# A change to a kernel

A Trainium2 kernel in raw Bass. Each change is traced through the code before it is run; then its result is given, and at the end why.

## The inputs

From the reference program:

~~~python
kernel_name = 'mk_prb_d1_jaxref_r4_513f70'
~~~

The reference program's inputs, by name, type and shape:

~~~text
L0_attn_x: float32 [1, 2048, 512]
L0_attn_slope_rate: float32 [16, 1, 1]
L0_attn_W_qkvu: float32 [2048, 512]
L0_attn_W_out: float32 [512, 512]
L0_ffn_w_router: float32 [512]
L0_ffn_wq: float32 [512, 2048]
L0_ffn_bq: float32 [2048]
L0_ffn_wk: float32 [512, 1024]
L0_ffn_bk: float32 [1024]
L0_ffn_wv: float32 [512, 1024]
L0_ffn_bv: float32 [1024]
L0_ffn_wo: float32 [2048, 512]
L0_ffn_w_gate: float32 [512, 2048]
L0_ffn_w_up: float32 [512, 2048]
L0_ffn_w_down: float32 [2048, 512]
L0_ffn_ln1_w: float32 [512]
L0_ffn_ln2_w: float32 [512]
~~~

## The kernel

This version passes the check below. Parts that the changes do not touch are left out, as marked.

~~~python
import math
import concourse.bass as bass
from concourse import mybir
from contextlib import ExitStack
P = 128
N_TOK, DM = 2048, 512
NH, DH = 16, 32
NK = DM // P
GROUP = 256
G = N_TOK // GROUP
CH = GROUP // P
N_TILES = N_TOK // P
SEL = N_TOK // 8
# ... lines 14 to 16 left out
PER_SLOT = NPROJ // CH
XT_AHEAD = 4
NX, NXN, NXR, NUO = 4, 4, 3, 3
KB = 1024
def build(nc, x, xT, WT, WoT, s_hid, s_head, w_router, wq, bq, wk, bk, wv, bv, wo, w_gate, w_up,
# ... lines 22 to 33 left out
    with ctx:
# ... lines 35 to 48 left out
        KT, QT, VT, UT = ([at(f"{n}{p}", 80 + 16 * p + 4 * i, [P, CH, DM] if n == "VT" else [P, NK, GROUP]) for p in range(2)]
                          for i, n in enumerate(("KT", "QT", "VT", "UT")))
        raw_w = {q: at(f"raw_{q}", kb, [P, NK, DM]) for q, kb in (("K", 80), ("V", 88), ("Q", 96), ("U", 104))}
# ... lines 52 to 62 left out
        XA = at("XA", 132, [P, 2, NK, P])
# ... lines 64 to 116 left out
        score_all, n_ge, n_gt, n_eq, rank, chosen, place, before = (col(N_TILES) for _ in range(8))
# ... lines 118 to 124 left out
        source = {"K": wide(wk), "V": wide(wv), "Q": wide(wq), "O": tall(wo), "G": wide(w_gate), "U": wide(w_up),
# ... lines 126 to 164 left out
        def ln_tiles(N):
            return [M for M in (2 * N + 7, 2 * N + 8) if NXN <= M < N_TILES]
# ... lines 167 to 182 left out
        def xt_bank(M):
            return B[6] if M == 1 else turn_bank
        def proj_bank(tile):
            return B[{2: 0, 3: 1, 4: 4, 5: 7}.get(tile, 2 + tile % 2)]
        def tiles4(ap):
            return ap.rearrange("p (k m) -> p k m", k=4)
        def chunk(tiles, N):
            return tiles[N // CH % 2][:, :, N % CH * P:(N % CH + 1) * P]
# ... lines 191 to 200 left out
        ln_out, xt_sub, xt_ok = sems("ln_out_0 ln_out_1 ln_out_2 ln_out_3"), *sems("xt_sub xt_ok")
        xa_in, uo_out = (sems(f"{n}_even {n}_odd") for n in ("xa_in", "uo_out"))
# ... lines 203 to 210 left out
        k_w_hi, k_w_lo, q_w_hi, q_w_lo, v_w_hi, v_w_lo = sems("k_w_hi k_w_lo q_w_hi q_w_lo v_w_hi v_w_lo")
        u_w_hi, u_w_lo, o_w_hi, o_w_lo = sems("u_w_hi u_w_lo o_w_hi o_w_lo")
        var_ok, rstd_ok, xn_ok, score_ok, gains_ok = sems("var_ok rstd_ok xn_ok score_ok gains_ok")
        xt_ps, xt_hi, xt_lo, proj_ps, proj_sb = sems("xt_ps xt_hi xt_lo proj_ps proj_sb")
        q_dec, kt_ps, k_dec = sems("q_dec kt_ps k_dec")
        s_ps, masked, inter_ps, kv_ps, pv_ps = sems("s_ps masked inter_ps kv_ps pv_ps")
        state_dk, state_ok, uo_ok, sq_ok, sum_sq, rms_ps, ms_ok, r_ok = sems(
            "state_dk state_ok uo_ok sq_ok sum_sq rms_ps ms_ok r_ok")
        uo_hi, uo_lo, out_ps, base_ok, final_ok = sems("uo_hi uo_lo out_ps base_ok final_ok")
        turned_ps, turned_ok, compared, tied, counted = sems("turned_ps turned_ok compared tied counted")
        rank_ok, cnt_ps, oh_ok, idx_ps, idx_ok, pick_read = sems("rank_ok cnt_ps oh_ok idx_ps idx_ok pick_read")
        dve_chain, pool_chain, state_zero = sems("dve_chain pool_chain state_zero")
        fw_hi, fw_lo = sems("fw_hi fw_lo")
        var_s_ok, r_s_ok, hs_ok, ht_ps, tab_ps = sems("var_s_ok r_s_ok hs_ok ht_ps tab_ps")
        cs_ok, ht_hi, ht_lo, sel_ok = sems("cs_ok ht_hi ht_lo sel_ok")
        unit_ps, unit_b, rope_ok, value_ok = sems("unit_ps unit_b rope_ok value_ok")
        sc_ps, sm_ok, exp_ok, pn_ok, pt_ps, pt_ok = sems("sc_ps sm_ok exp_ok pn_ok pt_ps pt_ok")
        sum_ok, ot_ps, ot_hi, ot_lo, wo_ps = sems("sum_ok ot_ps ot_hi ot_lo wo_ps")
        gate_exp, gate_ok = sems("gate_exp gate_ok")
        ao_ok, g_ps, u_ps, sg_ok, mt_ok, mt_hi, mt_lo = sems("ao_ok g_ps u_ps sg_ok mt_ok mt_hi mt_lo")
        down_ps, delta_ok = sems("down_ps delta_ok")
        def last_use(b):
            if b < 3:
                return proj_ps, NPROJ * (G - 1) + 2 * (b + 2)
            k, i = order[b - 3][0], int(order[b - 3][1])
            if k in "KVQ":
                return unit_ps, units.index((f"{k}{i}", 1)) + 1
            return {"O": (wo_ps, 4 * i + 4), "G": (g_ps, 2 * i + 2), "U": (u_ps, 2 * i + 2),
                    "D": (down_ps, i + 1)}[k]
        def proj_tiles(N):
            group = N // CH + 1
            return [NPROJ * group + PER_SLOT * (N % CH) + i for i in range(PER_SLOT)] if group < G else []
        def unit_at(N, position):
            return 4 * (N - (N_TILES - CH)) + position if N >= N_TILES - CH else None
        slots_of_chunks = range(-CH, N_TILES)
        block = ctx.enter_context(nc.Block())
        @block.sync
        def _(sp):
            def load_x(M):
                if M >= NX:
                    sp.wait_ge(xn_ok, M - NX + 1)
                sp.dma_start(X[M % NX][:], x_t[M]).then_inc(x_in[M % NX], 16)
            def store_xn(M):
                sp.wait_ge(xn_ok, M + 1)
                sp.dma_start(xn_t[M], XN[M % NXN][:]).then_inc(xn_out[M % NXN], 16)
            def store_ln(M):
# ... lines 257 to 266 stand in the diff
                for part, src in enumerate((park_h, park_l)):
                    sp.dma_start(uo_all[N, part], src[:, N % 2].bitcast(f32).rearrange("p k m -> p (k m)"))\
                        .then_inc(uo_out[N % 2], 16)
            def load_uo(N):
                if N == 0:
                    sp.wait_ge(xt_lo, N_TILES)
                elif N == 1:
                    sp.wait_ge(ht_ps, 2), sp.wait_ge(sel_ok, NS)
                elif N == 2:
                    sp.wait_ge(state_ok, N_TILES - 1)
                else:
                    sp.wait_ge(out_ps, N - NUO + 1)
                sp.wait_ge(uo_out[N % 2], 32 * (N // 2 + 1))
                for part, dst in enumerate((uoh, uol)):
                    sp.dma_start(dst[N % NUO][:].bitcast(f32).rearrange("p k m -> p (k m)"), uo_all[N, part])\
                        .then_inc(ur_in[N % NUO], 16)
            def load_x_again(N):
                if N < 2:
                    sp.wait_ge(tab_ps, 1)
                elif N < NXR:
                    for c in range(2):
                        sp.wait_ge(uo_out[c], 32 * N_TILES // 2)
                else:
                    sp.wait_ge(stored[N % NXR], 16 * (N // NXR))
                sp.dma_start(XR[N % NXR][:], x_t[N]).then_inc(xr_in[N % NXR], 16)
            def store(N):
                sp.wait_ge(final_ok, N + 1)
                sp.dma_start(out_t[N], XR[N % NXR][:]).then_inc(stored[N % NXR], 16)
            def load_block(b):
                k = order[b]
                if b == 0:
                    sp.wait_ge(idx_ps, 1)
                elif b < 3:
                    sp.wait_ge(proj_ps, NPROJ * (G - 1) + 2)
                else:
                    sp.wait_ge(fw_lo, b - 2)
                sp.dma_start(raw[b % 3][:], source[k[0]](int(k[1]))).then_inc(raw_in[b % 3], 16)
            load_x(0)
            sp.dma_start(shead, s_head.partition_broadcast(P)).then_inc(shead_in, 16)
            load_x(1)
            sp.dma_start(shid, s_hid).then_inc(shid_in, 16)
            for k in range(NK):
                sp.dma_start(raw_w["K"][:, k, :], WT_v[:, k, DM:2 * DM]).then_inc(w_raw_k[k], 16)
            load_x(2)
            for k in range(NK):
                sp.dma_start(raw_w["Q"][:, k, :], WT_v[:, k, 0:DM]).then_inc(w_raw_q[k], 16)
            load_x(3)
            sp.dma_start(raw_w["V"][:], WT_v[:, :, 2 * DM:3 * DM]).then_inc(w_raw["V"], 16)
# ... lines 315 to 320 stand in the diff
            load_x(NXN + 2)
            sp.dma_start(raw_out[:], WoT_v).then_inc(out_w_in, 16)
            for N in slots_of_chunks:
                if N == -1:
                    load_turned(N + XT_AHEAD + 1)
                for M in ln_tiles(N):
                    if M + 3 < N_TILES:
                        load_x(M + 3)
                    store_ln(M)
                for M in ln_tiles(N):
                    store_xn(M)
                if NXN < N + XT_AHEAD + 1 < N_TILES:
                    load_turned(N + XT_AHEAD + 1)
                if N == RANK - 1:
                    sp.wait_ge(turned_ok, 1)
                    sp.dma_start(scores_t, score_rows[:]).then_inc(score_out, 16)
                    sp.wait_ge(score_out, 16), sp.wait_ge(xn_ok, N_TILES)
                    for s in range(NXN):
                        sp.wait_ge(xn_out[s], 16 * (N_TILES // NXN))
                    sp.dma_start(s_bc[:], scores.partition_broadcast(P)).then_inc(sbc_in, 16)
                if N == RANK + 2:
                    for dst, src in ((bqkv[:, 0:FKV], bk), (bqkv[:, FKV:FKV + FH], bq), (bqkv[:, FKV + FH:], bv),
                                     (ln12[:, 0, :], ln1), (ln12[:, 1, :], ln2)):
                        sp.dma_start(dst, src).then_inc(part_in, 16)
                if N >= 1:
                    store_uo(N - 1)
                if N == N_TILES - 4:
                    load_block(0)
                    load_block(1)
                    load_block(2)
                if N == N_TILES - 3:
                    load_block(3)
                if N == N_TILES - 2:
                    load_block(4)
                    load_uo(0)
                    load_uo(1)
                    load_x_again(0)
                    load_x_again(1)
                if N == N_TILES - 1:
                    load_block(5)
                    load_block(6)
            load_block(7)
            load_uo(2)
            store_uo(N_TILES - 1)
            for h in range(STEPS):
                if h in out_at:
                    n = out_at[h]
                    load_uo(n + NUO)
                    store(n)
                    load_x_again(n + 2)
                    if h == out_steps[-1]:
                        load_x_again(n + 3)
                if h in load_at:
                    load_block(block_of[load_at[h]])
            for b in range(block_of["D0"] + 1, len(order)):
                load_block(b)
                if b == block_of["D0"] + 1:
                    for N in late_outs:
                        store(N)
            for c in range(NXR):
                sp.wait_ge(stored[c], 16 * len(range(c, N_TILES, NXR)))
        @block.scalar
        def _(act):
            def first_weights_hi(q, loaded, done, quarters):
                for k in quarters:
                    act.wait_ge(loaded[k], 16)
                    S.activation(W_SPLIT[q][0][:, k, :], raw_w[q][:, k, :], ACT.Copy).then_inc(done, 1)
            def weights_hi(q, high):
                act.wait_ge(w_raw[q], 16)
                for k in range(NK):
                    S.activation(W_SPLIT[q][0][:, k, :], raw_w[q][:, k, :], ACT.Copy).then_inc(high, 1)
            def out_weights_hi():
# ... lines 393 to 403 stand in the diff
            def evacuate(tile):
                g, i = tile // NPROJ, tile % NPROJ
                name, j = "KQVU"[i // 2], i % 2
                act.wait_ge(proj_ps, tile + 1)
                if j == 0:
                    used = CH * max(g - 1, 0)
                    if name == "K":
                        act.wait_ge(q_w_lo if g else k_w_lo, NK), act.wait_ge(s_ps, used), act.wait_ge(kt_ps, used)
                    if name == "Q":
                        act.wait_ge(q_w_lo, NK), act.wait_ge(s_ps, used), act.wait_ge(q_dec, used)
                    if name == "V":
                        act.wait_ge(u_w_lo if g else v_w_lo, NK), act.wait_ge(pv_ps, used), act.wait_ge(kv_ps, used)
                    if name == "U":
                        act.wait_ge(v_w_lo, NK), act.wait_ge(u_w_lo, NK), act.wait_ge(uo_ok, used)
                if name == "V":
                    dst = VT[g % 2][:, j, :]
                else:
                    dst = {"K": KT, "Q": QT, "U": UT}[name][g % 2][:, 2 * j:2 * j + 2, :].rearrange("p k m -> p (k m)")
                S.activation(dst, proj_bank(tile)[:], ACT.Silu if name in "KQ" else ACT.Copy).then_inc(proj_sb, 1)
            def count_marks(n):
                if n is not None:
                    act.wait_ge(compared, n + 1)
                    S.activation(marks[n % 2][:], marks[n % 2][:], ACT.Copy, accum_out=n_ge[:, n:n + 1])\
                        .then_inc(counted, 1)
            def mean_square(N):
                act.wait_ge(rms_ps, N + 1)
                S.activation(ms_all[:, N:N + 1], rms_bank(N)[:, 0:1], ACT.Identity, bias=eps_rms).then_inc(ms_ok, 1)
            def decay_tables(part):
                act.wait_ge(iota_ok, 3), act.wait_ge(lag_ok, 1), act.wait_ge(shead_in, 16)
                if part == 1:
                    act.wait_ge(shid_in, 16)
                    for k in range(NK):
                        S.activation(QD[:, k, :], ahead[:], ACT.Exp, scale=shid[:, k:k + 1])
                    S.activation(bdec, shid, ACT.Exp, scale=-float(P))
                    S.activation(KD[:].rearrange("p (h d) -> p h d", h=NH), shead.unsqueeze(2).to_broadcast([P, NH, DH]),
                                 ACT.Exp, scale=age).then_inc(decays_ok, 1)
                for h in (range(0, 4), range(4, 8), range(8, NH))[part]:
                    ins = S.activation(DEC[:, by_row(h), :], lag[:], ACT.Exp, scale=shead[:, h:h + 1])
                ins.then_inc(decays_ok, 1)
            def block_hi(b):
                act.wait_ge(raw_in[b % 3], 16 * (b // 3 + 1))
                act.wait_ge(*last_use(b))
                S.activation(halves(b)[0][:], raw[b % 3][:], ACT.Copy).then_inc(fw_hi, 1)
            def hidden_high(n):
                act.wait_ge(part_in, 16 * 5)
# ... lines 449 to 453 left out
                                       scale=ln12[:, n, k:k + 1])
                    if k % 2:
                        ins.then_inc(ht_hi, 1)
            def unit_values(u):
                act.wait_ge(unit_ps, u + 1)
                S.activation(unit_dst(u), job_bank("unit", u)[:], ACT.Copy).then_inc(value_ok, 1)
            def uo_high(N):
                act.wait_ge(uo_ok, N + 1)
                if N >= 2:
                    act.wait_ge(uo_out[N % 2], 32 * (N // 2))
                S.activation(park_h[:, N % 2], uo[:, N % 2], ACT.Copy).then_inc(uo_hi, 1)
            def base(N):
                act.wait_ge(xr_in[N % NXR], 16 * (N // NXR + 1)), act.wait_ge(gains_ok, 1)
                S.activation(XR[N % NXR][:], XR[N % NXR][:], ACT.Identity, scale=gain[:, N:N + 1],
                             bias=shift[:, N:N + 1]).then_inc(base_ok, 1)
            def in_position(N, position, tiles):
                u = unit_at(N, position)
                if tiles:
                    evacuate(tiles[position])
                elif u is not None and units[u][0][0] == "V":
                    unit_values(u)
            act.wait_ge(consts, 1)
            S.activation(table_dump[:, 0:1], eps_rms, ACT.Exp)
            decay_tables(0)
            first_weights_hi("K", w_raw_k, k_w_hi, (0, 1))
            xt_high(0)
            xt_high(1)
            first_weights_hi("K", w_raw_k, k_w_hi, (2, 3))
            first_weights_hi("Q", w_raw_q, q_w_hi, range(NK))
            decay_tables(1)
            weights_hi("V", v_w_hi)
            decay_tables(2)
            S.activation(table_dump[:, 1:2], eps_rms, ACT.Silu)
            for N in slots_of_chunks:
                tiles = proj_tiles(N)
                if N == N_TILES - 3:
                    block_hi(0)
                in_position(N, 0, tiles)
                count_marks(ranked(N, 0))
                in_position(N, 1, tiles)
                if 1 <= N < N_TILES - CH:
                    mean_square(N - 1)
                if N == HIDDEN + 1:
                    hidden_high(0)
                if N == N_TILES - 3:
# ... lines 499 to 510 stand in the diff
                    base(0)
                    base(1)
                if N == 1:
                    out_weights_hi()
                if N >= 0:
                    act.wait_ge(uo_ok, N + 1)
                    act.wait_ge(sum_sq, N)
                    S.activation(sq[:], sums, ACT.Square).then_inc(sq_ok, 1)
                    uo_high(N)
                if N == N_TILES - 1:
                    act.wait_ge(sel_ok, NS)
                    S.activation(gate, sel_score, ACT.Exp, scale=-1.0).then_inc(gate_exp, 1)
                    mean_square(N - 1)
                    block_hi(5)
                count_marks(ranked(N, 2))
                in_position(N, 3, tiles)
                count_marks(ranked(N, 3))
                if N == N_TILES - 3:
                    block_hi(2)
                if N == N_TILES - 2:
                    block_hi(4)
            def normalised(h):
                act.wait_ge(sum_ok, h + 1)
                if h >= 2:
                    act.wait_ge(pt_ps, h - 1)
                for t, cols in ((0, slice(0, P)), (1, slice(P, 3 * P))):
                    ins = S.activation(PN[:, h % 2, cols], PR[:, h % 2, cols], ACT.Copy, scale=pinv[:, h % 2, t:t + 1])
                ins.then_inc(pn_ok, 1)
            for h in range(STEPS):
                p, g = h - PT_AT, h - PV_AT
                if h == 1:
                    block_hi(block_of["Q2"])
                if h < FH:
                    act.wait_ge(sm_ok, h + 1)
                    if h >= 2:
                        act.wait_ge(pn_ok, h - 1)
                    for t, cols in ((0, slice(0, P)), (1, slice(P, 3 * P))):
                        ins = S.activation(PR[:, h % 2, cols], SM[:, h % 2, cols], ACT.Exp, scale=-1.0,
                                           bias=ntop[:, h % 2, t:t + 1], accum_out=psum_[:, h % 2, t:t + 1])
                    ins.then_inc(exp_ok, 1)
                if h == 1:
                    mean_square(N_TILES - 1)
                if 0 <= p < FH:
                    act.wait_ge(pt_ps, p + 1)
                    if p >= 2:
# ... lines 556 to 565 left out
                    if g >= 2:
                        act.wait_ge(wo_ps, g - 1)
                    S.activation(OTh[:, g % 2, :], B[5][:, 0:SEL], ACT.Identity, bias=value_bias(g)).then_inc(ot_hi, 1)
                if h == FH + 1:
                    block_hi(block_of["U0"])
            act.wait_ge(var_s_ok, 2)
            act.wait_ge(gate_ok, 1)
            for t in range(NS):
                ins = S.activation(ao[:, t, :], B[6 + t][:], ACT.Copy, scale=gate[:, t:t + 1])
            ins.then_inc(ao_ok, 1)
            base(late_outs[0])
            base(late_outs[1])
            hidden_high(1)
            block_hi(block_of["G1"])
            base(late_outs[2])
            for j in range(4):
                for p in range(2):
                    m = 2 * j + p
                    act.wait_ge(g_ps, m + 1)
                    if m >= 2:
                        act.wait_ge(mt_ok, m - 1)
                    S.activation(sg[:, m % 2, :], B[m % 2][:], ACT.Silu).then_inc(sg_ok, 1)
                block_hi(block_of[f"G{j}"] + 3) if block_of[f"G{j}"] + 3 < len(order) else None
                for p in range(2):
                    m = 2 * j + p
                    act.wait_ge(mt_ok, m + 1)
                    S.activation(MTh[j][:, 2 * p:2 * p + 2, :].rearrange("p h m -> p (h m)"), staged[:, m % 2, :],
                                 ACT.Copy).then_inc(mt_hi, 1)
                for b in range(block_of[f"G{j}"] + 4, (block_of[f"G{j + 1}"] if j < 3 else len(order)) + 3):
                    if b < len(order):
                        block_hi(b)
        @block.vector
        def _(dve):
            ch = Chain(dve, dve_chain)
            V.memset(minus_half, -0.5)
            V.memset(mean1, 1.0 / DM)
            V.memset(eps_rms, 1e-6).then_inc(consts, 1)
            def ln_stats(M):
                s = M % NX
                dve.wait_ge(x_in[s], 16 * (M // NX + 1))
                ch.link(V.bn_stats(stats[:, s, :], X[s][:]))
                ch.link(V.bn_aggr(mv[:, M, :], stats[:, s, :]))
                V.tensor_scalar(var_eps[:, M:M + 1], mv[:, M, 1:2], 1e-5, None, ALU.add).then_inc(var_ok, 1)
            def ln_norm(M):
                s = M % NX
# ... lines 611 to 617 stand in the diff
                dve.wait_ge(wr_in, 16), dve.wait_ge(xn_ok, M + 1)
                if M:
                    dve.wait_ge(score_ok, M)
                V.tensor_tensor_reduce(out=dump[:], in0=XN[M % NXN][:], in1=wr_b[:], scale=1.0, scalar=0.0, op0=ALU.mult,
                                       op1=ALU.add, accum_out=score_all[:, M:M + 1]).then_inc(score_ok, 1)
            def gains():
                ch.link(V.tensor_tensor(shift, mv[:, :, 0], rstd, ALU.mult))
                V.tensor_scalar(gain, rstd, 1.0, None, ALU.add)
                V.tensor_scalar(shift, shift, -1.0, None, ALU.mult).then_inc(gains_ok, 1)
# ... lines 627 to 641 stand in the diff
                dve.wait_ge(turned_ps, 1)
                V.tensor_copy(score_rows[:], pick_bank[0:N_TILES, 0:P]).then_inc(turned_ok, 1)
            def first_weights_lo(q, high, done, quarters=range(NK)):
                for k in quarters:
                    dve.wait_ge(high, k + 1)
                    V.tensor_tensor(W_SPLIT[q][1][:, k, :], raw_w[q][:, k, :], W_SPLIT[q][0][:, k, :].bitcast(f32),
                                    ALU.subtract).then_inc(done, 1)
            def compare(n):
                if n is None:
                    return
                me = score_all[:, n:n + 1]
                if n == 0:
                    dve.wait_ge(sbc_in, 16), dve.wait_ge(score_ok, N_TILES)
                if n >= 2:
                    dve.wait_ge(counted, n - 1)
                if n:
                    V.tensor_scalar(marks[n % 2][:, 0:n * P], s_bc[:, 0:n * P], me, None, ALU.is_ge)
                V.tensor_scalar(marks[n % 2][:, n * P:], s_bc[:, n * P:], me, None, ALU.is_gt).then_inc(compared, 1)
                V.scalar_tensor_tensor(out=ties[:, n * P:(n + 1) * P], in0=s_bc[:, n * P:(n + 1) * P], scalar=me,
                                       in1=below[:], op0=ALU.is_equal, op1=ALU.mult,
                                       accum_out=n_eq[:, n:n + 1]).then_inc(tied, 1)
            def choose_tokens():
                dve.wait_ge(counted, N_TILES), dve.wait_ge(tied, N_TILES)
                ch.link(V.tensor_tensor(rank, n_ge, n_eq, ALU.add))
                V.tensor_scalar(chosen, rank, float(SEL), None, ALU.is_lt)
                V.tensor_scalar(chosen_b[:], rank, float(SEL), None, ALU.is_lt).then_inc(rank_ok, 1)
            def place_tokens():
                dve.wait_ge(cnt_ps, 1), dve.wait_ge(rank_ok, 1)
                ch.link(V.tensor_copy(n_gt, pick_bank[:, N_TILES:2 * N_TILES]))
                ch.link(V.tensor_tensor_scan(before, n_gt, n_ge, 0.0, ALU.add, ALU.bypass))
                ch.link(V.tensor_tensor(before, before, n_gt, ALU.subtract))
                V.tensor_tensor(place, pick_bank[:, 0:N_TILES], before, ALU.add).then_inc(pick_read, 1)
                ch.link(V.tensor_scalar(n_eq, chosen, -float(N_TOK), float(N_TOK), ALU.mult, ALU.add))
                dve.wait_ge(pick_read, 1)
                ch.link(V.tensor_tensor(place, place, n_eq, ALU.add))
                for n in range(N_TILES):
                    ins = V.tensor_scalar(one_hot[:, n, :], slots[:], place[:, n:n + 1], None, ALU.is_equal)
                ins.then_inc(oh_ok, 1)
            def token_indices():
                dve.wait_ge(idx_ps, 1)
                V.tensor_copy(idx_f, pick_bank[:, 0:2 * NS]).then_inc(pick_read, 1)
                dve.wait_ge(pick_read, 2)
                for t in range(NS):
                    ins = V.scalar_tensor_tensor(out=idx[:, t:t + 1], in0=idx_f[:, 2 * t + 1:2 * t + 2],
                                                 scalar=float(P), in1=idx_f[:, 2 * t:2 * t + 1], op0=ALU.mult,
                                                 op1=ALU.add)
                ins.then_inc(idx_ok, 1)
            def mask(N):
                dve.wait_ge(s_ps, N + 1), dve.wait_ge(pv_ps, N), dve.wait_ge(dec_ok, 1)
                for r in range(4):
                    heads = slice(NK * r, NK * r + NK)
                    V.tensor_tensor(A[:, heads, :], tiles4(score_banks[r][:]), DEC[:, heads, :], ALU.mult)\
# ... lines 694 to 710 left out
            def normed(n, src):
                for t in range(NS):
                    ins = V.tensor_tensor_reduce(out=hs_of[n][:, t, :], in0=src[:, t, :], in1=src[:, t, :], scale=1.0,
# ... lines 714 to 717 left out
                for t in range(NS):
                    ins = V.tensor_scalar(hs_of[n][:, t, :], src[:, t, :], r_s[:, t:t + 1], None, ALU.mult)
# ... lines 720 to 736 left out
            def low_of(dst, src, high, done):
                V.tensor_tensor(dst, src, high.bitcast(f32), ALU.subtract).then_inc(done, 1)
            def stage(u):
                k, p = units[u]
                if k[0] == "V":
                    return
                n = kq_count(u) - 1
                dve.wait_ge(unit_ps, u + 1), dve.wait_ge(cs_ok, 1), dve.wait_ge(part_in, 16 * 5)
                if n:
                    dve.wait_ge(rope_ok, n)
                half = P // 2
                for i in range(2):
                    head = 4 * int(k[1]) + 2 * p + i + (FKV if k[0] == "Q" else 0)
                    src, bias = job_bank("unit", u)[:, i * SEL:(i + 1) * SEL], bqkv[:, head:head + 1]
                    V.scalar_tensor_tensor(out=rope1[:, i, :], in0=src, scalar=bias, in1=CS[:, 0, :], op0=ALU.add,
                                           op1=ALU.mult)
                    for a, b in ((0, half), (half, 0)):
                        ins = V.scalar_tensor_tensor(out=rope2[a:a + half, i, :], in0=src[b:b + half],
                                                     scalar=bias[b:b + half], in1=CS[b:b + half, 1, :], op0=ALU.add,
                                                     op1=ALU.mult)
                ins.then_inc(unit_b, 1)
                if u >= in_chunks:
                    dve.wait_ge(unit_b, n + 1)
                    V.tensor_tensor(unit_dst(u), rope1[:], rope2[:], ALU.add).then_inc(rope_ok, 1)
            def in_position(N, position):
                compare(ranked(N, position))
                u = unit_at(N, position)
                if u is not None:
                    stage(u)
            def uo_low(N):
                dve.wait_ge(uo_hi, N + 1)
                low_of(park_l[:, N % 2], uo[:, N % 2], park_h[:, N % 2], uo_lo)
            def final(N):
                dve.wait_ge(out_ps, N + 1), dve.wait_ge(base_ok, N + 1)
                dve.wait_ge(r_ok, 1 + N // (N_TILES // 2))
                V.scalar_tensor_tensor(out=XR[N % NXR][:], in0=job_bank("out", N)[:], scalar=r_all[:, N:N + 1],
                                       in1=XR[N % NXR][:], op0=ALU.mult, op1=ALU.add).then_inc(final_ok, 1)
            hs_of = (hs, delta)
            dve.wait_ge(iota_ok, 1)
            V.tensor_scalar(lag[:], lag[:], 0.0, None, ALU.min).then_inc(lag_ok, 1)
            for M in range(CH):
                ln_stats(M)
            for M in range(CH):
                ln_norm(M)
            first_weights_lo("K", k_w_hi, k_w_lo, (0,))
            for M in range(CH):
                xt_low(M)
            first_weights_lo("K", k_w_hi, k_w_lo, (1, 2, 3))
            first_weights_lo("Q", q_w_hi, q_w_lo)
            for M in range(CH, NXN):
                ln_stats(M)
# ... lines 788 to 803 stand in the diff
                    squares_summed(N - 1)
                    uo_low(N - 1)
                if N == CHOOSE:
                    choose_tokens()
                if N == HIDDEN:
                    dve.wait_ge(picked, 16 * 2 * NS)
                    normed(0, xsn)
                for M in ln_tiles(N) if N > -CH else []:
                    ln_stats(M)
                if 0 <= N < N_TILES - 2:
                    key_decayed(N)
                in_position(N, 0)
                if N >= N_TILES - CH:
                    squares_summed(N - 1)
                    uo_low(N - 1)
                if NXN <= N + XT_AHEAD < N_TILES:
                    turned_norm(N + XT_AHEAD)
                if N == N_TILES - 2:
                    key_decayed(N)
                for M in ln_tiles(N) if N > -CH else []:
                    router(M - NXN)
                    ln_norm(M)
                if N == RANK - 2:
                    for M in range(N_TILES - NXN, N_TILES):
                        router(M)
                if N == RANK - 1:
                    gains()
                    scores_turned()
                in_position(N, 1)
                if CH + 1 < N + XT_AHEAD < N_TILES:
                    xt_low(N + XT_AHEAD)
                if N == CHOOSE:
                    place_tokens()
                if N < N_TILES - CH:
                    in_position(N, 2)
                if N == HIDDEN + 1:
                    hidden_low(0)
                    rotations()
                if N >= 0:
                    gated(N)
                if 0 <= N < N_TILES - 1:
                    new_state(N)
                if N >= N_TILES - CH:
                    in_position(N, 2)
                if N == HIDDEN + 1:
# ... lines 849 to 921 left out
        def _(pool):
# ... lines 923 to 960 left out
            def q_decayed(N):
                pool.wait_ge(inter_ps, N), pool.wait_ge(decays_ok, 3), pool.wait_ge(proj_sb, NPROJ * (N // CH) + 4)
# ... lines 963 to 967 left out
            def gather():
                pool.wait_ge(idx_ok, 1)
                for t in range(NS):
                    for dst, src in ((xsn[:, t, :], xn_all), (tab[:, t * 2 * FD:(t + 1) * 2 * FD], rope)):
                        Q.indirect_dma_start(out=dst, out_offset=None, in_=src,
# ... lines 973 to 983 left out
            for M in range(CH):
                ln_rstd([M])
            Q.memset(state[:], 0.0).then_inc(state_zero, 1)
            ln_rstd(range(CH, NXN))
# ... lines 988 to 1048 left out
        def _(pe):
# ... lines 1050 to 1054 left out
            def transposed(M):
                pe.wait_ge(masks_ok, 1), pe.wait_ge(xn_ok, M + 1)
                if M >= 2:
                    pe.wait_ge(xt_lo, M)
                for k in range(NK):
                    ins = T.transpose(xt_bank(M)[:, k * P:(k + 1) * P], XN[M][:, k * P:(k + 1) * P], ident[:])
                ins.then_inc(xt_ps, 1)
            def project(tile):
# ... lines 1063 to 1065 left out
                if i == 0 and g:
                    pe.wait_ge(xt_lo, CH * (g + 1))
                if g == 0 and j == 0 and name in "VU":
                    pe.wait_ge(v_w_lo if name == "V" else u_w_lo, NK)
# ... lines 1070 to 1072 left out
                if tile == 0:
                    pe.wait_ge(xt_hi, CH)
                    for n, (w, xt) in enumerate(((w_split[0], xTh), (w_split[0], xTl), (w_split[1], xTh))):
                        for k, half in ((k, half) for k in range(NK) for half in range(2)):
                            if half == 0 and n != 1:
                                pe.wait_ge(k_w_lo if n else k_w_hi, k + 1)
                            if n == 1 and k == half == 0:
                                pe.wait_ge(xt_lo, CH)
# ... lines 1081 to 1103 left out
            def score(N):
                pe.wait_ge(proj_sb, NPROJ * (N // CH) + 6), pe.wait_ge(masked, 4 * N)
# ... lines 1106 to 1132 left out
            def keys_turned(N):
                pe.wait_ge(xt_lo, NXN), pe.wait_ge(state_ok, N)
# ... lines 1135 to 1137 left out
            def attend(N):
                pe.wait_ge(q_dec, N + 1), pe.wait_ge(state_ok, N), pe.wait_ge(state_zero, 1), pe.wait_ge(ms_ok, min(N, N_TILES - 3))
                pe.wait_ge(proj_sb, NPROJ * (N // CH) + 6), pe.wait_ge(masked, 4 * N + 4)
# ... lines 1141 to 1148 left out
                for h in range(NH):
                    c = DH * column_of(h)
                    ins = T.matmul(sum_of(h // 4)[c:c + DH], VT[N // CH % 2][:, N % CH, DH * h:DH * h + DH],
                                   A[:, by_row(h), :], start=False, stop=True, skip_group_check=True)
                ins.then_inc(pv_ps, 1)
            def new_keys_values(N):
                pe.wait_ge(k_dec, N + 1)
                for h in range(NH):
                    j, r = h // 4, h % 4
                    cols = slice(DH * h, DH * h + DH)
                    ins = T.matmul(turn_bank[DH * r:DH * r + DH, j * DH:(j + 1) * DH], kdec[:, cols],
                                   VT[N // CH % 2][:, N % CH, cols], start=True, stop=True)
# ... lines 1161 to 1201 left out
                    u = bank_jobs[n][1]
                    if units[u][0][0] == "V":
                        pe.wait_ge(value_ok, value_count(u))
                    else:
                        pe.wait_ge(unit_b, kq_count(u))
            def pair(bank, b, p):
                high, low = halves(b)
                for i in range(2):
                    cols = slice((2 * p + i) * P, (2 * p + i + 1) * P)
                    for k in range(NK):
                        ins = split_matmuls(bank[:, i * SEL:(i + 1) * SEL], (high[:, k, cols], low[:, k, cols]),
                                            (HTh[:, k, :], HTl[:, k, :]), k == 0, k == NK - 1)
                return ins
            def unit(u):
                k, p = units[u]
                b = block_of[k]
                block_ready(b)
                bank_free(("unit", u))
                bank = job_bank("unit", u)
                if k[0] == "V":
                    high, low = halves(b)
                    for n in range(NK):
                        rows = slice(p * P, (p + 1) * P)
                        ins = split_matmuls(bank[:], (HTh[:, n, rows], HTl[:, n, rows]), (high[:, n, :], low[:, n, :]),
                                            n == 0, n == NK - 1)
                else:
                    ins = pair(bank, b, p)
                ins.then_inc(unit_ps, 1)
            def in_position(N, position):
                tiles, u = proj_tiles(N), unit_at(N, position)
                if tiles:
                    project(tiles[position])
                elif u is not None:
                    if u == 0:
                        pe.wait_ge(ht_hi, NK // 2), pe.wait_ge(ht_lo, NK)
                    unit(u)
            def awake(times):
                pe.wait_ge(masks_ok, 1)
                for n in range(times):
                    T.matmul(B[0][:, 0:P], ident[:], ident[:], start=True, stop=True)
            awake(12)
            transposed(0)
            transposed(1)
            awake(6)
            for N in slots_of_chunks:
# ... lines 1247 to 1257 stand in the diff
                in_position(N, 0)
                if N == INDEX:
                    index_chosen()
                if N < N_TILES - 1:
                    keys_turned(N)
                in_position(N, 1)
                if 1 <= N < N_TILES - CH:
                    rms(N - 1)
                if N == HIDDEN + 1:
                    rotations_turned()
                    hidden_transposed(0)
                if N == RANK - 1:
                    scores_turned()
                if N == CHOOSE:
                    count_chosen()
                if N == N_TILES - 1:
                    attend(N)
                in_position(N, 2)
                if N >= N_TILES - CH:
                    rms(N - 1)
                if N < N_TILES - 1:
                    attend(N)
                    new_keys_values(N)
                in_position(N, 3)
            for h in range(STEPS):
                if h == 0:
                    pe.wait_ge(ms_ok, N_TILES - 1)
                if h < FH:
                    kv = h // (FH // FKV)
                    pe.wait_ge(rope_ok, kq_count(unit_needed(h) - 1)), pe.wait_ge(masked, 4 * N_TILES)
                    if h == 1:
                        pe.wait_ge(uo_ok, N_TILES), pe.wait_ge(sq_ok, N_TILES)
                    if h >= 2:
                        pe.wait_ge(sm_ok, h - 1)
                    for rows, width, at in ((slice(0, P), P, 0), (slice(P, SEL), SEL, P)):
                        ins = T.matmul(B[h % 2][:, at:at + width], QR[h // 4][:, h % 4, rows], KR[:, kv, 0:width],
                                       start=True, stop=True)
                    ins.then_inc(sc_ps, 1)
                if h in unit_of_step:
                    unit(unit_of_step[h])
                if h == 1:
                    rms(N_TILES - 1)
                p = h - PT_AT
                if 0 <= p < FH:
                    pe.wait_ge(pn_ok, p + 1), pe.wait_ge(pt_ok, p), pe.wait_ge(ms_ok, N_TILES)
# ... lines 1303 to 1333 left out
            def gate_up(j):
                for k, done, first in (("G", g_ps, 0), ("U", u_ps, 2)):
                    b = block_of[f"{k}{j}"]
                    block_ready(b)
                    for p in range(2):
# ... lines 1339 to 1341 left out
                        elif k == "U":
# ... lines 1343 to 1401 left out
~~~

## The check

Each version is built for the chip and then run in the instruction-level simulator with its race detector on. The run must end, and the outputs must be finite and agree with the reference within bounds. A version can fail by a data race, a semaphore race, a deadlock, NaN or inf, wrong values, a read of memory that it has not written, or a refusal by the build. The simulator fills memory that was never written with NaN and refuses most reads of bytes that still belong to an earlier tile. The race detector takes semaphore waits and drains, with what follows from them, as order. Queue order serves between TensorE's matmuls and transposes, except in the row-tile case below; on another engine it does not order a compute instruction's write after an earlier compute instruction's read, whatever the distance. It also counts as data races, when nothing orders them, two engines on one PSUM bank and 32-partition quadrant, reads included; two matmuls from different row tiles of one tiling mode into one bank and quadrant; and two Pool instructions in which different Q7 cores both read or both write the same 16 partitions, the cores being counted from each operand's start partition. A wait on an engine's compute instruction covers its earlier compute instructions. Most reads of SBUF or PSUM bytes last written under another tensor's name are refused, padding included.

## Change 1, to the kernel above

~~~diff
--- before.py
+++ after.py
@@ -257,10 +257,10 @@
                 sp.wait_ge(rstd_ok, M + 1)
                 sp.dma_start(ln_all[M].rearrange("(p t) -> p t", t=2), mv[:, M, :]).then_inc(ln_out[M % NXN], 16)
             def load_turned(M):
-                if M >= NXN + 2:
+                if M >= CH + 2:
                     sp.wait_ge(xt_lo, M - 1)
                 sp.dma_start(XA[:, M % 2].rearrange("p k t -> p (k t)"), xT_t[M]).then_inc(xa_in[M % 2], 16)
-                sp.wait_ge(ln_out[M % NXN], 16 * (M // NXN))
+                sp.wait_ge(ln_out[M % NXN], 16 * (M // NXN + (M % NXN >= CH)))
                 sp.dma_start(MR[:, M % 2, :], ln_all[M].partition_broadcast(P)).then_inc(xa_in[M % 2], 16)
             def store_uo(N):
                 sp.wait_ge(uo_lo, N + 1)
@@ -315,6 +315,10 @@
             sp.dma_start(wr_b[:], w_router.partition_broadcast(P)).then_inc(wr_in, 16)
             sp.dma_start(raw_w["U"][:], WT_v[:, :, 3 * DM:4 * DM]).then_inc(w_raw["U"], 16)
             load_x(4)
+            for M in range(CH, NXN):
+                store_ln(M)
+            for M in range(CH, NXN):
+                load_turned(M)
             for M in range(NXN):
                 store_xn(M)
             load_x(NXN + 1)
@@ -393,11 +397,11 @@
                 act.wait_ge(out_w_in, 16)
                 S.activation(Woh[:], raw_out[:], ACT.Copy).then_inc(o_w_hi, 1)
             def xt_high(M):
-                if M < NXN:
+                if M < CH:
                     act.wait_ge(xt_ps, M + 1)
                     src = tiles4(xt_bank(M)[:])
                 else:
-                    act.wait_ge(xt_ok, M - NXN + 1)
+                    act.wait_ge(xt_ok, M - CH + 1)
                     src = XA[:, M % 2]
                 act.wait_ge(proj_ps, NPROJ * max(M // CH - 1, 0))
                 S.activation(xTh[:, M // CH % 2, :, M % CH * P:(M % CH + 1) * P], src, ACT.Copy).then_inc(xt_hi, 1)
@@ -499,12 +503,16 @@
                     block_hi(1)
                 if N == N_TILES - 2:
                     block_hi(3)
-                if N + XT_AHEAD < N_TILES:
+                if NXN <= N + XT_AHEAD < N_TILES:
                     xt_high(N + XT_AHEAD)
                 count_marks(ranked(N, 1))
                 if N == -2:
                     weights_hi("U", u_w_hi)
+                if N == -1:
+                    xt_high(CH)
                 in_position(N, 2, tiles)
+                if N == -1:
+                    xt_high(NXN - 1)
                 if N == N_TILES - 2:
                     mean_square(N - 1)
                 if N == N_TILES - 1:
@@ -611,7 +619,7 @@
                 dve.wait_ge(rstd_ok, M + 1)
                 if M >= NXN:
                     dve.wait_ge(xn_out[M % NXN], 16 * (M // NXN)), dve.wait_ge(score_ok, M - NXN + 1)
-                    dve.wait_ge(xt_ps, min(M - NXN + 1, NXN))
+                    dve.wait_ge(xt_ps, min(M - NXN + 1, CH))
                 V.tensor_scalar(XN[M % NXN][:], X[s][:], mv[:, M, 0:1], rstd[:, M:M + 1], ALU.subtract,
                                 ALU.mult).then_inc(xn_ok, 1)
             def router(M):
@@ -627,15 +635,15 @@
             def xt_low(M):
                 at = slice(M % CH * P, (M % CH + 1) * P)
                 dve.wait_ge(xt_hi, M + 1)
-                src = tiles4(xt_bank(M)[:]) if M < NXN else XA[:, M % 2]
+                src = tiles4(xt_bank(M)[:]) if M < CH else XA[:, M % 2]
                 V.tensor_tensor(xTl[:, M // CH % 2, :, at], src, xTh[:, M // CH % 2, :, at].bitcast(f32),
                                 ALU.subtract).then_inc(xt_lo, 1)
             def turned_norm(M):
-                dve.wait_ge(xa_in[M % 2], 32 * ((M - NXN) // 2 + 1))
+                dve.wait_ge(xa_in[M % 2], 32 * ((M - CH) // 2 + 1))
                 both = MR[:, M % 2, :].rearrange("p (m t) -> p m t", t=2)
                 V.tensor_tensor(XA[:, M % 2], XA[:, M % 2], both[:, :, 0].unsqueeze(1).to_broadcast([P, NK, P]),
                                 ALU.subtract).then_inc(xt_sub, 1)
-                dve.wait_ge(xt_sub, M - NXN + 1)
+                dve.wait_ge(xt_sub, M - CH + 1)
                 V.tensor_tensor(XA[:, M % 2], XA[:, M % 2], both[:, :, 1].unsqueeze(1).to_broadcast([P, NK, P]),
                                 ALU.mult).then_inc(xt_ok, 1)
             def scores_turned():
@@ -788,16 +796,17 @@
             for M in range(CH, NXN):
                 ln_norm(M)
             first_weights_lo("V", v_w_hi, v_w_lo)
+            first_weights_lo("U", u_w_hi, u_w_lo)
+            for M in range(CH, NXN):
+                turned_norm(M)
+            ln_stats(NXN)
             xt_low(CH)
-            first_weights_lo("U", u_w_hi, u_w_lo)
-            ln_stats(NXN)
+            xt_low(NXN - 1)
             router(0)
             ln_norm(NXN)
             for N in slots_of_chunks:
                 if N >= 0:
                     mask(N)
-                if N == -1:
-                    xt_low(N + XT_AHEAD)
                 if N == INDEX:
                     token_indices()
                 if 1 <= N < N_TILES - CH:
@@ -1247,11 +1256,7 @@
                 if N < 0:
                     in_position(N, 0)
                     in_position(N, 1)
-                    if N == -1:
-                        transposed(N + XT_AHEAD)
                     in_position(N, 2)
-                    if N == -2:
-                        transposed(N + XT_AHEAD)
                     in_position(N, 3)
                     continue
                 score(N)
~~~

### Trace

1. The hunks in the diff's order.
 - SP `load_turned`: the reuse threshold goes from M >= 6 to M >= 4. The `ln_out` target gains 16 for M % 4 >= 2. It touches XA, MR, `xa_in` and `ln_out`.
 - SP prologue: adds `store_ln(2)`, `store_ln(3)`, `load_turned(2)` and `load_turned(3)` before the `store_xn` loop.
 - ACT `xt_high`: PSUM is the source only for M < 2; otherwise XA, with `xt_ok` >= M - 1.
 - ACT loop: `xt_high(2)` and `xt_high(3)` move to N = -1, around position 2.
 - DVE `ln_norm`: `xt_ps` is capped at 2.
 - DVE `xt_low`, `turned_norm`: offsets become CH.
 - DVE prologue: U low parts first, then `turned_norm(2)` and `(3)`, `ln_stats(4)`, `xt_low(2)` and `(3)`; `xt_low(3)` leaves the loop.
 - PE: `transposed(2)` and `transposed(3)` removed.

2. Constants: CH = 2, NXN = 4, N_TILES = 16, XT_AHEAD = 4. NPROJ is 8, from four names and two halves, so PER_SLOT = 4. N = -2 projects tiles 0..3, and N = -1 projects 4..7.

3. Does each `ln_out` target equal the stores made? Slots 0 and 1 are stored for M = 4, 8, 12 and 5, 9, 13. Slots 2 and 3 now also take M = 2 and 3.
 - M = 2: 16·(0+1) = 16, one store.
 - M = 4: 16. M = 6: 32, from stores 2 and 6.
 - M = 10: 48, from 2, 6, 10. M = 15: 64, from 3, 7, 11, 15.
 Every target matches.

4. Can a different store meet one of those waits? `load_turned(6)` runs at N = 1, after `store_ln(10)` has been issued, so two stores on slot 2 may both be counted. The DMA rules in the Trainium skill say that completion is not FIFO per issuing engine, so the hazard deserves a look. `store_ln(10)` follows `load_x(13)`, which waits `xn_ok` >= 10. `ln_norm(9)` needs `xn_out[1]` >= 32, hence `store_xn(5)` landed, and that was issued after `store_ln(6)`. This is strict proof if, for these two stores, the full count of `store_xn(5)` shows that `store_ln(6)` has landed too. The pair (6, 10), however, stood in the earlier version with the same chain, at target 16 instead of 32, and that version passes. The new stores 2 and 3 add no further pair, because `load_turned(2)` and `(3)` wait for each to reach 16 on SP before store 6 or 7 is issued. The exposure is unchanged.

5. `xa_in`: each load adds 16 for XA and 16 for MR. M = 2 and 3 give 32 on each parity, and `32 * ((M - CH) // 2 + 1)` asks 32. M = 4 asks 64, and M = 15 asks 32·7 = 224, from 3, 5, ..., 15. Only the full total meets a wait, because the next load of that parity is held by `xt_lo`.

6. Is XA or MR overwritten too early? `load_turned(4)` waits `xt_lo` >= 3, so `xt_low(2)` is done. That follows `turned_norm(2)` on DVE, and through `xt_hi` >= 3 the ACT read of XA[0]. The increment covers earlier DVE instructions, so the MR read is covered too. M = 5 waits for 4, covering tile 3. M = 2 and 3 are first users and have no earlier XA tile.

7. `xt_sub` and `xt_ok`: tile 2 makes 1, tile 3 makes 2, tile 4 makes 3; `M - CH + 1` agrees. The in-place multiply waits on `xt_sub`, and `xt_high` on `xt_ok`. `xt_low` reads XA after `xt_hi`, which follows `xt_ok`.

8. Is each tile handled exactly once? ACT: prologue 0 and 1, then 2 and 3 at N = -1, and `NXN <= N + XT_AHEAD` starts with 4 at N = 0. DVE: prologue 0..3; the loop test `CH + 1 < N + XT_AHEAD` refuses 3 at N = -1 and starts with 4; `turned_norm` also starts at 4 in the loop. Both ends run to 15 at N = 11. Counts stay in order.

9. Deadlock at the start? SP: `store_ln(3)` needs `rstd_ok` >= 4, hence `ln_stats(2)` and `(3)` and the Pool. Those depend on x tiles and Q weights already issued. U's raw load and `load_x(4)` stand earlier in the queue. DVE then reaches the U low parts, which need `u_w_hi`, made by ACT at N = -2 after `evacuate(0)` and `evacuate(1)`. PE supplies those from `xt_lo` >= 2 and `k_w_lo`, both earlier on DVE.

10. At N = -1 ACT does `evacuate(4)` and `evacuate(5)`, then `xt_high(2)`, which needs `turned_norm(2)`. DVE gets there after V and U low parts, without a later ACT action. `evacuate(6)` needs PE's U projection, whose `u_w_lo` >= 4 is already made. `xt_high(3)` follows, freeing `xt_low(3)`. `ln_norm(4)` needs `store_xn(0)`, which follows the two turned loads on SP; these need only landed DMAs. `load_turned(4)` sits behind `store_xn(4)`, whose `xn_ok` >= 5 comes after `xt_low(2)`. No cycle.

11. The removed PE blocks took waits on `masks_ok`, `xn_ok` 3 and 4, and `xt_lo` 2 and 3. Does any access lose its order? `masks_ok` is already waited in `awake`. `project(0)` waits `xt_lo` >= CH, so the readers of `turn_bank` and B[6] are done. Group 1 waits `xt_lo` >= 4, covering both halves of xT slot 1. `keys_turned(0)` also waits `xt_lo` >= 4 before reusing its bank.

12. `xt_ps` now ends at 2. `ln_norm(4)` asks 1, and M = 5 onward asks 2. XN[2] is rewritten at M = 6 after `xn_out[2]` and `score_ok` >= 3; PE no longer reads it.

13. Earlier DMA into XA and MR: formerly the first write followed `store_xn(4)`, thus all first-phase weight work; now it follows only about `rstd_ok` >= 4. If a start-up table shared 132..136 KiB, or MR's bytes, a race would follow. The printed raw weights end at 112, and XA spans 4 KiB from 132. MR's address and the other placements are left out, so nothing printed shows such an overlap. `raw_out` was live alongside XA before, so it cannot share it.

14. Values: XA holds transposed x, with `mv`'s mean subtracted and column 1 multiplied, the path tiles 4..15 already use. `rstd_ok` guards the store of `mv`. Shapes [P, 4, 128] agree with the destination, and all engines may use these SBUF operands.

15. No fault follows from the printed lines. The riskiest new access is the reload of XA and MR for tile 4 over tile 2, closed by `sp.wait_ge(xt_lo, M - 1)` under `M >= CH + 2`. The remaining doubt is an overlay unseen in step 13, which would be a race. The forecast is that the version will pass.

Verdict before the run: it passes the check (chance of passing: 79 in 100).

### Result

The version passed the check. It also gave the right result on a Trainium2 chip.

## Why change 1 passed

A near version deadlocked:

~~~text
DeadlockException: Deadlock detected!
simulate(): machine quiescent with 17 timeline(s) still parked — deadlock:
  core 0 I-1536: parked on SemWait { wait: SyncWait { sync_type: semaphore, id: 163, ant_name: Some("u_w_hi"), wait_mode: sem_ge_imm, wait_value: Some(1), wait_reg: None }, receive_overhead_ns: 7 }
  core 0 I-220: parked on SemWait { wait: SyncWait { sync_type: semaphore, id: 168, ant_name: Some("rstd_ok"), wait_mode: sem_ge_imm, wait_value: Some(5), wait_reg: None }, receive_overhead_ns: 0 }
[cut]
~~~

From that version to this one:

~~~diff
--- before.py
+++ after.py
@@ -504,10 +504,14 @@
                 if N == N_TILES - 2:
                     block_hi(3)
-                if N + XT_AHEAD < N_TILES:
+                if NXN <= N + XT_AHEAD < N_TILES:
                     xt_high(N + XT_AHEAD)
                 count_marks(ranked(N, 1))
                 if N == -2:
                     weights_hi("U", u_w_hi)
+                if N == -1:
+                    xt_high(CH)
                 in_position(N, 2, tiles)
+                if N == -1:
+                    xt_high(NXN - 1)
                 if N == N_TILES - 2:
                     mean_square(N - 1)
~~~

The easiest place to break was ACT at N = -2. Tile 2 now comes from XA, so `xt_high` waits `xt_ok` >= M - 1. That count is made by `turned_norm(2)`, which stands on DVE behind `first_weights_lo("U", u_w_hi, u_w_lo)`, which waits `u_w_hi` >= 1. ACT makes `u_w_hi` in `weights_hi("U", u_w_hi)` at N = -2.

The near version's guard, `if N + XT_AHEAD < N_TILES:`, let `xt_high(2)` run at N = -2 just before that call. ACT waited for DVE and DVE for ACT. The message shows I-1536 parked on `u_w_hi` >= 1, which fits DVE. The wait on `rstd_ok` >= 5 is likely SP's `store_ln(4)`: `ln_stats(4)` sits on DVE behind the same block. ACT's own wait is not in the printed part.

The guard `NXN <= N + XT_AHEAD` skips M = 2 and 3 there, and N == -1 runs both after the U weights. `xt_high(3)` comes after position 2. In the earlier kernel tile 2 waited `xt_ps` from PE's `transposed`, so no cycle existed. The deciding rule, that each engine issues its waits in program order, comes from the code and the message.

The trace in hindsight. The forecast was right. Steps 9 and 10 decided it: DVE reaches the U low parts, which need `u_w_hi`, "made by ACT at N = -2 after `evacuate(0)` and `evacuate(1)`", with no `xt_high` between. Step 8 quotes the guard that ensures this, though step 15 named the XA reload as riskiest instead.

The recounts agree: 32, 64 and 224 for `xa_in`; 16, 32, 48 and 64 for `ln_out`; `xt_lo` >= 3 for tile 4.

Step 13 rested on left-out placements of MR and other buffers; the pass settles that no overlay raced in the simulator. Step 4's doubt about stores 6 and 10 also raised no report there; the correct chip result does not prove that completion order.

To carry over. When a tile's producer moves from one engine to another, follow each in-order queue between the new wait and its increment, and check that the waiting engine does not owe the producer something later in its own program, as ACT owed `u_w_hi` here.
